# A change to a kernel

A Trainium2 kernel in Tile for eight cores. Each change is traced through the code before it is run; then its result is given, and at the end why.

## The inputs

From the reference program:

~~~python
kernel_name = 'mk_decoder_postln_d1_seqx_r8_dc769d'
~~~

The reference program's inputs, by name, type and shape, before any split over the cores:

~~~text
x: bfloat16 [2, 512, 128]
ctx_1024: bfloat16 [2, 32, 128]
L0_attn_ln1_w: bfloat16 [128]
L0_attn_ln1_b: bfloat16 [128]
L0_attn_q_w: bfloat16 [128, 128]
L0_attn_q_b: bfloat16 [128]
L0_attn_k_w: bfloat16 [128, 128]
L0_attn_k_b: bfloat16 [128]
L0_attn_v_w: bfloat16 [128, 128]
L0_attn_v_b: bfloat16 [128]
L0_attn_o_w: bfloat16 [128, 128]
L0_attn_o_b: bfloat16 [128]
L0_attn_ln2_w: bfloat16 [128]
L0_attn_ln2_b: bfloat16 [128]
L0_attn_fc_w: bfloat16 [512, 128]
L0_attn_fc_b: bfloat16 [512]
L0_attn_proj_w: bfloat16 [128, 512]
L0_attn_proj_b: bfloat16 [128]
L0_xattn_Wq: bfloat16 [128, 128]
L0_xattn_bq: bfloat16 [128]
L0_xattn_Wk: bfloat16 [128, 128]
L0_xattn_bk: bfloat16 [128]
L0_xattn_Wv: bfloat16 [128, 128]
L0_xattn_bv: bfloat16 [128]
L0_ffn_w_g: bfloat16 [128, 8]
L0_ffn_c_fc: bfloat16 [8, 128, 512]
L0_ffn_c_proj: bfloat16 [8, 512, 128]
~~~

## The kernel

This version passes the check below.

~~~python
from contextlib import ExitStack
import numpy as np
import ml_dtypes
import concourse.bass as bass
from concourse import mybir
BF = mybir.dt.bfloat16
F32 = mybir.dt.float32
ALU = mybir.AluOpType
ACT = mybir.ActivationFunctionType
AX = mybir.AxisListType
EPS = 1e-5
CAP = 320.0
SCALE = float(1.0 / np.sqrt(128.0))
def input_shard_spec():
    return {
        "x": ("core_a", ("core_b", "hbm"), None),
        "ctx_1024": ("core_a", None, None),
    }
FILL = (11, 3, 1, 5, 0, 0, 0, 0, 0, 0, 0, 0, 5, 8, 5, 6, 1, 16, 5, 9, 4, 5, 0)
RFC, RO, RP, RBK, RBV, RVB, RONE = 0, 4, 5, 6, 7, 8, 32
def _consts():
    bf = ml_dtypes.bfloat16
    p = np.arange(128)
    h, d = p // 8, p % 8
    same_h = h[:, None] == h[None, :]
    picks = np.zeros((128, 2))
    picks[[RVB + 1, RONE], 0] = 1.0
    picks[[RVB + 2, RONE], 1] = 1.0
    first = np.concatenate([np.eye(128), d[:, None] == d[None, :], picks], axis=1)
    collect = np.stack([same_h & (d[None, :] == e) for e in range(8)], axis=1)
    upper = p[:, None] < p[None, :]
    eight = np.broadcast_to(p[:, None] < 8, (128, 128))
    center = np.eye(128) - 1.0 / 128
    second = np.concatenate([same_h, collect.reshape(128, 1024), center, upper, eight], axis=1)
    before = np.zeros((8, 128, 128))
    for r in range(8):
        before[r, :r, :] = 1.0
    as_bf = lambda a: np.ascontiguousarray(a.astype(np.float32).astype(bf))
    return as_bf(first), as_bf(second), as_bf(before.reshape(1024, 128))
def kernel(tc, ins, outs):
    with tc.manual_schedule():
        _body(tc, ins, outs)
def _body(tc, ins, outs):
    nc = tc.nc
    out = outs[0]
    first_np, second_np, before_np = _consts()
    c_first = nc.inline_tensor(first_np, name="c_first")
    c_second = nc.inline_tensor(second_np, name="c_second")
    c_before = nc.inline_tensor(before_np, name="c_before")
    groups = [list(range(8))]
    with (
        tc.sbuf_pool(name="w", bufs=1) as W,
        tc.sbuf_pool(name="s", bufs=1) as S,
        tc.tile_pool(name="ps", bufs=1, space=bass.MemoryType.PSUM) as P,
        ExitStack() as stack,
    ):
        def psum(bank, shape, dt=F32, name=None):
            return P.tile(shape, dt, name=name or f"ps{bank}", tag=f"b{bank}")
        nc.scalar.preload_act_table_set("natural_log_exp_and_others")
        ones = W.tile([128, 128], BF, name="ones")
        nc.vector.memset(ones[:], 1.0)
        junk = [psum(0, [128, 512], name="junk")]
        fill = iter(FILL)
        def warm(width=128):
            for _ in range(next(fill)):
                nc.tensor.matmul(junk[0][:, 512 - width : 512], lhsT=ones[:], rhs=ones[:, 0:1].to_broadcast([128, width]), start=True, stop=True)
        def load(name, shape, src, eng=None, dt=BF):
            t = W.tile(shape, dt, name=name)
            (eng or nc.sync).dma_start(out=t[:], in_=src)
            return t
        qkvb, rows, rows2 = (W.tile([128, 128], BF, name=n) for n in ("qkvb", "rows", "rows2"))
        nc.vector.memset(qkvb[:], 0.0)
        nc.vector.memset(qkvb[RONE : RONE + 1, :], 1.0)
        nc.vector.memset(rows[:], 0.0)
        nc.vector.memset(rows2[:], 0.0)
        def row(tile, i, key):
            nc.sync.dma_start(out=tile[i : i + 1, :], in_=ins[key][None, :])
        col = lambda k: ins[k][:].rearrange("(p o) -> p o", o=1)
        x_sb = load("x_sb", [128, 128], ins["x"][0, :, :])
        wq = load("wq", [128, 128], ins["L0_attn_q_w"][:, :], nc.gpsimd)
        first = load("first", [128, 258], c_first[:, :])
        wv = load("wv", [128, 128], ins["L0_attn_v_w"][:, :])
        ln1 = W.tile([128, 2], BF, name="ln1")
        nc.gpsimd.dma_start(out=ln1[:, 0:1], in_=col("L0_attn_ln1_w"))
        wk = load("wk", [128, 128], ins["L0_attn_k_w"][:, :])
        nc.gpsimd.dma_start(out=ln1[:, 1:2], in_=col("L0_attn_ln1_b"))
        row(qkvb, RVB, "L0_attn_v_b")
        row(qkvb, RVB + 1, "L0_attn_k_b")
        row(qkvb, RVB + 2, "L0_attn_q_b")
        fcw = load("fcw", [128, 4, 128], ins["L0_attn_fc_w"].rearrange("(j f) c -> f j c", j=4))
        second = load("second", [128, 1536], c_second[:, :])
        wo = load("wo", [128, 128], ins["L0_attn_o_w"][:, :])
        prw = load("prw", [128, 4, 128], ins["L0_attn_proj_w"].rearrange("c (j f) -> c j f", j=4))
        row(rows, RO, "L0_attn_o_b")
        nc.sync.dma_start(out=rows[RFC : RFC + 4, :], in_=ins["L0_attn_fc_b"][:].rearrange("(j f) -> j f", j=4))
        ln2 = W.tile([128, 2], BF, name="ln2")
        nc.sync.dma_start(out=ln2[:, 0:1], in_=col("L0_attn_ln2_w"))
        nc.sync.dma_start(out=ln2[:, 1:2], in_=col("L0_attn_ln2_b"))
        row(rows, RP, "L0_attn_proj_b")
        cfc, cpr = [], []
        def load_cfc(i):
            cfc.append(load(f"cfc{i}", [128, 4, 512], ins["L0_ffn_c_fc"][4 * i : 4 * i + 4, :, :].rearrange("e d f -> d e f")))
        load_cfc(0)
        ctx = load("ctx", [32, 128], ins["ctx_1024"][0, :, :])
        xwq = load("xwq", [128, 128], ins["L0_xattn_Wq"][:, :])
        xwk = load("xwk", [128, 128], ins["L0_xattn_Wk"][:, :])
        row(rows2, RBK, "L0_xattn_bk")
        row(rows2, RBV, "L0_xattn_bv")
        bq = load("bq", [128, 1], col("L0_xattn_bq"))
        load_cfc(1)
        xwv = load("xwv", [128, 128], ins["L0_xattn_Wv"][:, :])
        wg = load("wg", [128, 8], ins["L0_ffn_w_g"][:, :])
        pid = nc.sync.partition_id()
        before = load("before", [128, 128], c_before[bass.ds(pid * 128, 128), :])
        for i in range(8):
            cpr.append(load(f"cpr{i}", [128, 4, 128], ins["L0_ffn_c_proj"][i, :, :].rearrange("(j f) c -> f j c", j=4)))
        ident, dmat = first[:, 0:128], first[:, 128:256]
        same_h = second[:, 0:128]
        collect = second[:, 128:1152].rearrange("p (e j) -> p e j", e=8)
        center, upper, eight = second[:, 1152:1280], second[:, 1280:1408], second[:, 1408:1536]
        st = W.tile([128, 9], F32, name="st")
        nc.vector.memset(st[:, 6:8], 0.0)
        nc.vector.memset(st[:, 8:9], 128.0 * EPS)
        mhalf = W.tile([128, 1], F32, name="mhalf")
        nc.vector.memset(mhalf[:], -0.5)
        pexp = W.tile([128, 128], BF, name="pexp")
        nc.vector.memset(pexp[:], 0.0)
        vx = W.tile([128, 128], BF, name="vx")
        nc.vector.memset(vx[:], 0.0)
        allc = W.tile([128, 16], BF, name="allc")
        nc.vector.memset(allc[:], 0.0)
        def pick(i, n=128):
            return ident[:, i : i + 1].to_broadcast([128, n])
        def pick1(i):
            return first[:, 256 + i : 257 + i].to_broadcast([128, 128])
        def mm(out, lhsT, rhs, start=False, stop=False, **kw):
            nc.tensor.matmul(out, lhsT=lhsT, rhs=rhs, start=start, stop=stop, **kw)
        def stats(src, name, on_pool=False):
            nc.vector.bn_stats(out=st[:, 0:6], in_=src)
            mv = S.tile([128, 2], F32, name=name + "_mv")
            nc.vector.bn_aggr(out=mv[:], in_=st[:])
            rs = S.tile([128, 1], F32, name=name + "_rs")
            if on_pool:
                nc.gpsimd.tensor_tensor(out=rs[:], in0=mv[:, 1:2], in1=mhalf[:], op=ALU.pow)
            else:
                ln = S.tile([128, 1], F32, name=name + "_ln")
                nc.scalar.activation(out=ln[:], in_=mv[:, 1:2], func=ACT.Ln)
                nc.scalar.activation(out=rs[:], in_=ln[:], func=ACT.Exp, scale=-0.5)
            return mv, rs
        def centered(src, mv, name):
            xc = S.tile([128, 128], F32, name=name)
            nc.vector.tensor_scalar(out=xc[:], in0=src, scalar1=mv[:, 0:1], scalar2=None, op0=ALU.subtract)
            return xc
        def scaled(xc, rs, name, dt=BF):
            o = S.tile([128, 128], dt, name=name)
            nc.vector.tensor_scalar(out=o[:], in0=xc[:], scalar1=rs[:, 0:1], scalar2=None, op0=ALU.mult)
            return o
        every = W.tile([128, 1024], BF, name="every")
        cc = stack.enter_context(tc.collective(replica_groups=groups, shared_outs=[allc[:], every[:]], sems=2))
        warm(256)
        warm()
        spread = W.tile([128, 8, 128], BF, name="spread")
        nc.gpsimd.tensor_copy(
            spread[:].rearrange("p e (h d) -> p e h d", d=8),
            ident.rearrange("p (h e o) -> p e h o", e=8, o=1).to_broadcast([128, 8, 16, 8]),
        )
        mv1, rs1 = stats(x_sb[:], "ln1")
        xc1 = centered(x_sb[:], mv1, "xc1")
        xn = scaled(xc1, rs1, "xn")
        wtp = psum(6, [128, 3, 128], BF)
        wT = W.tile([128, 3, 128], BF, name="wT")
        nc.tensor.transpose(wtp[:, 0, :], wv[:], ident)
        nc.tensor.transpose(wtp[:, 2, :], wq[:], ident)
        nc.tensor.transpose(wtp[:, 1, :], wk[:], ident)
        nc.scalar.copy(wT[:], wtp[:])
        warm()
        tp = psum(1, [128, 128], BF)
        nc.tensor.transpose(tp[:], xn[:], ident)
        xnT = S.tile([128, 128], BF, name="xnT")
        nc.vector.tensor_scalar(out=xnT[:], in0=tp[:], scalar1=ln1[:, 0:1], scalar2=ln1[:, 1:2], op0=ALU.mult, op1=ALU.add)
        v_ps, ka, kb, qa, qb = psum(2, [128, 128]), psum(3, [128, 128]), psum(6, [128, 128]), psum(7, [128, 128]), psum(1, [128, 128])
        warm()
        mm(v_ps[:], qkvb[:], pick(RVB), start=True)
        mm(v_ps[:], wT[:, 0, :], xnT[:], stop=True)
        def project(out, j, bias):
            mm(out[:], wT[:, j, :], xnT[:], start=True)
            mm(out[:], qkvb[:], bias, stop=True)
        project(ka, 1, pick(RVB + 1))
        project(kb, 1, pick1(0))
        vT = S.tile([128, 128], BF, name="vT")
        nc.vector.tensor_copy(vT[:], v_ps[:])
        vr = [psum(4, [128, 4, 128]), psum(5, [128, 4, 128])]
        warm()
        for e in range(4):
            mm(vr[0][:, e, :], spread[:, e, :], vT[:], start=True, stop=True)
        project(qa, 2, pick(RVB + 2))
        for e in range(4, 8):
            mm(vr[1][:, e - 4, :], spread[:, e, :], vT[:], start=True, stop=True)
        project(qb, 2, pick1(1))
        def feature(ya, yb, name):
            ex = S.tile([128, 128], F32, name=name + "_ex")
            nc.scalar.activation(out=ex[:], in_=ya[:], func=ACT.Exp)
            f = S.tile([128, 1, 128], BF, name=name)
            nc.vector.scalar_tensor_tensor(out=f[:, 0, :], in0=ex[:], scalar=1.0, in1=yb[:], op0=ALU.min, op1=ALU.max)
            return f
        def product(out, a, f, n):
            nc.vector.tensor_tensor(out=out, in0=a, in1=f[:].to_broadcast([128, n, 128]), op=ALU.mult)
        fk = feature(ka, kb, "fk")
        pr = S.tile([128, 8, 128], BF, name="pr")
        product(pr[:, 0:4, :], vr[0][:], fk, 4)
        ks = psum(2, [128, 128])
        warm()
        mm(ks[:], dmat, fk[:, 0, :], start=True, stop=True)
        fq = feature(qa, qb, "fq")
        vs = S.tile([128, 4, 128], BF, name="vs")
        nc.scalar.copy(vs[:], vr[1][:])
        kv0, kv1, kv2 = psum(3, [128, 4, 128]), psum(6, [128, 2, 128]), psum(7, [128, 2, 128])
        ftp = psum(0, [128, 4, 128], BF)
        for j in range(4):
            nc.tensor.transpose(ftp[:, j, :], fcw[:, j, :], ident)
        warm()
        mm(kv0[:], dmat, pr[:, 0:4, :], start=True, stop=True)
        product(pr[:, 4:8, :], vs[:], fk, 4)
        fcT = W.tile([128, 4, 128], BF, name="fcT")
        nc.scalar.copy(fcT[:], ftp[:])
        wtp2 = psum(4, [128, 2, 128], BF)
        nc.tensor.transpose(wtp2[:, 0, :], wo[:], ident)
        warm()
        mm(kv1[:], dmat, pr[:, 4:6, :], start=True, stop=True)
        mm(kv2[:], dmat, pr[:, 6:8, :], start=True, stop=True)
        rd = S.tile([128, 128], BF, name="rd")
        nc.vector.tensor_tensor(out=rd[:], in0=ks[:], in1=fq[:, 0, :], op=ALU.mult)
        kvs = S.tile([128, 2, 128], BF, name="kvs")
        nc.scalar.copy(kvs[:], kv1[:])
        rr = S.tile([128, 8, 128], BF, name="rr")
        product(rr[:, 0:4, :], kv0[:], fq, 4)
        den = psum(1, [128, 128])
        warm()
        mm(den[:], same_h, rd[:], start=True, stop=True)
        lden = S.tile([128, 128], F32, name="lden")
        nc.scalar.activation(out=lden[:], in_=den[:], func=ACT.Ln)
        rden = S.tile([128, 128], F32, name="rden")
        nc.scalar.activation(out=rden[:], in_=lden[:], func=ACT.Exp, scale=-1.0)
        product(rr[:, 6:8, :], kv2[:], fq, 2)
        product(rr[:, 4:6, :], kvs[:], fq, 2)
        woT = W.tile([128, 128], BF, name="woT")
        nc.scalar.copy(woT[:], wtp2[:, 0, :])
        ptp = psum(5, [128, 4, 128], BF)
        for j in range(4):
            nc.tensor.transpose(ptp[:, j, :], prw[:, j, :], ident)
        prT = W.tile([128, 4, 128], BF, name="prT")
        nc.scalar.copy(prT[:], ptp[:])
        at = psum(2, [128, 128])
        warm()
        for e in (0, 1, 2, 3):
            mm(at[:], collect[:, e, :], rr[:, e, :], start=(e == 0))
        x1, y1, y1T = psum(3, [128, 128]), psum(6, [128, 128]), psum(7, [128, 128])
        mm(x1[:], ident, x_sb[:], start=True)
        mm(x1[:], pick(RO), rows[:])
        warm()
        for e in (6, 7, 4, 5):
            mm(at[:], collect[:, e, :], rr[:, e, :], stop=(e == 5))
        for acc, l, r in ((y1, ident, x_sb[:]), (y1T, x_sb[:], ident)):
            mm(acc[:], l, r, start=True)
            mm(acc[:], l, r)
        atT = S.tile([128, 128], BF, name="atT")
        nc.vector.tensor_tensor(out=atT[:], in0=at[:], in1=rden[:], op=ALU.mult)
        hp = psum(1, [128, 4, 128])
        for j in range(4):
            mm(hp[:, j, :], rows[:], pick(RFC + j), start=(j == 0), skip_group_check=True)
        warm()
        mm(x1[:], atT[:], woT[:], stop=True)
        mm(y1[:], atT[:], woT[:])
        mm(y1T[:], woT[:], atT[:])
        mv2, rs2 = stats(x1[:], "ln2")
        nc.scalar.preload_act_table_set("gelu_and_others")
        xc2 = centered(x1[:], mv2, "xc2")
        for i in (RO, RP):
            mm(y1[:], pick(i), rows[:])
            mm(y1T[:], rows[:], pick(i))
        ctp = psum(4, [128, 32], BF)
        nc.tensor.transpose(ctp[:], ctx[:], ident[0:32, 0:32])
        ctxT = W.tile([128, 32], BF, name="ctxT")
        nc.vector.tensor_copy(ctxT[:], ctp[:])
        side = psum(5, [128, 512], name="side")
        mm(side[:, 0:128], xwq[:], center, start=True, stop=True)
        xn2 = scaled(xc2, rs2, "xn2")
        wqc = W.tile([128, 128], BF, name="wqc")
        nc.vector.tensor_copy(wqc[:], side[:, 0:128])
        junk[0] = psum(0, [128, 512], name="junk")
        warm()
        tp2 = psum(2, [128, 128], BF)
        nc.tensor.transpose(tp2[:], xn2[:], ident)
        xn2T = S.tile([128, 128], BF, name="xn2T")
        nc.vector.tensor_scalar(out=xn2T[:], in0=tp2[:], scalar1=ln2[:, 0:1], scalar2=ln2[:, 1:2], op0=ALU.mult, op1=ALU.add)
        warm()
        for j in range(4):
            mm(hp[:, j, :], fcT[:, j, :], xn2T[:], stop=(j == 3), skip_group_check=True)
        hT = S.tile([128, 4, 128], BF, name="hT")
        nc.scalar.activation(out=hT[:], in_=hp[:], func=ACT.Gelu)
        nc.scalar.preload_act_table_set("natural_log_exp_and_others")
        mm(side[:, 128:160], xwk[:], ctxT[:], start=True)
        mm(side[:, 128:160], rows2[:], pick(RBK, 32), stop=True)
        kT = W.tile([128, 32], BF, name="kT")
        nc.vector.tensor_copy(kT[:], side[:, 128:160])
        warm()
        mm(side[:, 160:192], wqc[:], kT[:], start=True, stop=True)
        mm(side[:, 192:224], bq[:].to_broadcast([128, 128]), kT[:], start=True, stop=True)
        gm = W.tile([128, 32], BF, name="gm")
        brep = W.tile([128, 32], F32, name="brep")
        nc.vector.tensor_scalar(out=gm[:], in0=side[:, 160:192], scalar1=SCALE, scalar2=None, op0=ALU.mult)
        nc.vector.tensor_scalar(out=brep[:], in0=side[:, 192:224], scalar1=SCALE, scalar2=None, op0=ALU.mult)
        warm()
        for j in range(4):
            mm(y1[:], hT[:, j, :], prT[:, j, :], stop=(j == 3))
        for j in range(4):
            mm(y1T[:], prT[:, j, :], hT[:, j, :], stop=(j == 3))
        mva, rsa = stats(y1[:], "lna", on_pool=True)
        y1Ts = S.tile([128, 128], BF, name="y1Ts")
        nc.vector.tensor_copy(y1Ts[:], y1T[:])
        mm(side[0:32, 224:352], ctxT[:], xwv[:], start=True)
        mm(side[0:32, 224:352], pick(RBV, 32), rows2[:], stop=True)
        mm(side[:, 352:360], ones[:], wg[:], start=True, stop=True)
        warm()
        sc = psum(2, [128, 32])
        mm(sc[:], y1Ts[:], gm[:], start=True, stop=True)
        nsg = W.tile([128, 8], F32, name="nsg")
        nc.scalar.copy(vx[0:32, :], side[0:32, 224:352])
        nc.scalar.mul(nsg[:], side[:, 352:360], -1.0)
        sb = S.tile([128, 32], F32, name="sb")
        nc.vector.scalar_tensor_tensor(out=sb[:], in0=sc[:], scalar=rsa[:, 0:1], in1=brep[:], op0=ALU.mult, op1=ALU.add)
        nmx = S.tile([128, 1], F32, name="nmx")
        nc.vector.tensor_reduce(out=nmx[:], in_=sb[:], axis=AX.X, op=ALU.max, negate=True)
        z = S.tile([128, 128], F32, name="z")
        nc.vector.tensor_scalar(out=z[:], in0=y1[:], scalar1=mva[:, 0:1], scalar2=rsa[:, 0:1], op0=ALU.subtract, op1=ALU.mult)
        ssum = S.tile([128, 1], F32, name="ssum")
        nc.scalar.activation(out=pexp[:, 0:32], in_=sb[:], func=ACT.Exp, bias=nmx[:], accum_out=ssum[:])
        rsum = S.tile([128, 1], F32, name="rsum")
        nc.vector.reciprocal(rsum[:], ssum[:])
        warm()
        tpb = psum(2, [128, 128], BF)
        nc.tensor.transpose(tpb[:], pexp[:], ident)
        pT = S.tile([128, 128], BF, name="pT")
        nc.vector.tensor_copy(pT[:], tpb[:])
        av = psum(4, [128, 128])
        warm()
        mm(av[:], pT[:], vx[:], start=True, stop=True)
        y2 = S.tile([128, 128], F32, name="y2")
        nc.vector.scalar_tensor_tensor(out=y2[:], in0=av[:], scalar=rsum[:, 0:1], in1=z[:], op0=ALU.mult, op1=ALU.add)
        y2b = S.tile([128, 128], BF, name="y2b")
        nc.scalar.copy(y2b[:], y2[:])
        mvb, rsb = stats(y2[:], "lnb")
        nc.scalar.preload_act_table_set("gelu_and_others")
        yc = centered(y2[:], mvb, "yc")
        warm()
        tpr = psum(7, [128, 128], BF)
        nc.tensor.transpose(tpr[:], y2b[:], ident)
        y2T = S.tile([128, 128], BF, name="y2T")
        nc.vector.tensor_copy(y2T[:], tpr[:])
        lg = psum(7, [128, 8])
        warm()
        mm(lg[:], y2T[:], wg[:], start=True, stop=True)
        ub = scaled(yc, rsb, "ub")
        lgs = S.tile([128, 1, 8], F32, name="lgs")
        nc.vector.scalar_tensor_tensor(out=lgs[:, 0, :], in0=nsg[:], scalar=mvb[:, 0:1], in1=lg[:], op0=ALU.mult, op1=ALU.add)
        tpu = psum(2, [128, 128], BF)
        warm()
        nc.tensor.transpose(tpu[:], ub[:], ident)
        m8 = S.tile([128, 8, 1], F32, name="m8")
        nc.vector.max(out=m8[:, :, 0], in_=lgs[:, 0, :])
        uT = S.tile([128, 128], BF, name="uT")
        nc.vector.tensor_copy(uT[:], tpu[:])
        msk = S.tile([128, 2, 8], BF, name="msk")
        nc.vector.tensor_tensor(out=msk[:], in0=lgs[:].to_broadcast([128, 2, 8]), in1=m8[:, 0:2, :].to_broadcast([128, 2, 8]), op=ALU.is_equal)
        mskf = msk[:].rearrange("p a b -> p (a b)")
        dl = S.tile([128, 1], F32, name="dl")
        nc.vector.tensor_scalar(out=dl[:], in0=m8[:, 0, :], scalar1=m8[:, 1, :], scalar2=rsb[:, 0:1], op0=ALU.subtract, op1=ALU.mult)
        th = S.tile([128, 1], F32, name="th")
        nc.scalar.activation(out=th[:], in_=dl[:], func=ACT.Tanh, scale=0.5)
        h2 = [None] * 8
        def up(e):
            t = psum((4, 5, 6)[e % 3], [128, 4, 128])
            for j in range(4):
                mm(t[:, j, :], cfc[e // 4][:, e % 4, 128 * j : 128 * j + 128], uT[:], start=True, stop=True)
            h2[e] = S.tile([128, 4, 128], BF, name=f"h2_{e}")
            nc.scalar.activation(out=h2[e][:], in_=t[:], func=ACT.Gelu)
        ye = [None] * 8
        def down(e):
            ye[e] = psum((1, 2, 7, 0)[e % 4], [128, 128])
            for j in range(4):
                mm(ye[e][:], h2[e][:, j, :], cpr[e][:, j, :], start=(j == 0), stop=(j == 3))
        warm()
        up(0)
        cnt = psum(7, [128, 16])
        mm(cnt[:], ones[:], mskf, start=True, stop=True)
        cnts = S.tile([1, 16], BF, name="cnts")
        nc.vector.tensor_copy(cnts[:], cnt[0:1, :])
        inc = cc.remote_dma_broadcast_einops(allc[0:8, :], cnts[:], remote_sem=cc.sems[0], repeat="R p f -> S (R p) f")
        cc.wait_inc(cc.sems[0], inc, acquire=[allc[:]])
        rk = psum(3, [128, 16])
        mm(rk[:], upper, mskf, start=True)
        up(1)
        u = scaled(yc, rsb, "u", F32)
        pp = S.tile([128, 2, 1], F32, name="pp")
        nc.vector.tensor_scalar(out=pp[:, 0, :], in0=th[:], scalar1=0.5, scalar2=0.5, op0=ALU.mult, op1=ALU.add)
        nc.vector.tensor_scalar(out=pp[:, 1, :], in0=th[:], scalar1=-0.5, scalar2=0.5, op0=ALU.mult, op1=ALU.add)
        wp = S.tile([128, 2, 8], F32, name="wp")
        nc.vector.tensor_tensor(out=wp[:], in0=msk[:], in1=pp[:].to_broadcast([128, 2, 8]), op=ALU.mult)
        acc = [u, None]
        def combine(e):
            nacc = S.tile([128, 128], F32, name=f"acc{e}")
            prev = acc[e % len(acc)]
            if prev is None:
                nc.vector.tensor_scalar(out=nacc[:], in0=ye[e][:], scalar1=we[:, e : e + 1], scalar2=None, op0=ALU.mult)
            else:
                nc.vector.scalar_tensor_tensor(out=nacc[:], in0=ye[e][:], scalar=we[:, e : e + 1], in1=prev[:], op0=ALU.mult, op1=ALU.add)
            acc[e % len(acc)] = nacc
        up(2)
        down(0)
        mm(rk[:], before[:], allc[:])
        mm(rk[:, 8:16], eight, allc[:, 0:8], stop=True)
        up(3)
        down(1)
        wkp = S.tile([128, 16], F32, name="wkp")
        nc.vector.scalar_tensor_tensor(out=wkp[:], in0=rk[:], scalar=CAP, in1=wp[:].rearrange("p a b -> p (a b)"), op0=ALU.is_lt, op1=ALU.mult)
        we = S.tile([128, 8], F32, name="we")
        nc.vector.tensor_tensor(out=we[:], in0=wkp[:, 0:8], in1=wkp[:, 8:16], op=ALU.add)
        up(4)
        down(2)
        up(5)
        combine(0)
        combine(1)
        down(3)
        up(6)
        combine(2)
        down(4)
        up(7)
        nc.scalar.preload_act_table_set("natural_log_exp_and_others")
        combine(3)
        down(5)
        combine(4)
        down(6)
        combine(5)
        both = S.tile([128, 128], F32, name="both")
        nc.vector.tensor_tensor(out=both[:], in0=acc[0][:], in1=acc[1][:], op=ALU.add)
        acc = [both]
        down(7)
        combine(6)
        combine(7)
        acc = acc[0]
        mvc, rsc = stats(acc[:], "lnc")
        ac = centered(acc[:], mvc, "ac")
        fin = scaled(ac, rsc, "fin")
        inc = cc.remote_dma_broadcast_einops(every[:], fin[:], remote_sem=cc.sems[1], repeat="R (a b) f -> S (R a) (b f)", sizes=dict(b=8))
        cc.wait_inc(cc.sems[1], inc, acquire=[every[:]])
        nc.sync.dma_start(out=out.rearrange("b (p k) c -> (b p) (k c)", k=8), in_=every[:])
~~~

## The check

Each version is built for the chip and then run in the instruction-level simulator with its race detector on. The run must end, and the outputs must be finite and agree with the reference within bounds. A version can fail by a data race, a semaphore race, a deadlock, NaN or inf, wrong values, a read of memory that it has not written, or a refusal by the build. The simulator fills memory that was never written with NaN and refuses most reads of bytes that still belong to an earlier tile. Tile gives a tile its slot at its first write; tiles of one tag take their slots in the order in which the code first writes them, while other ready work may be reordered; a deadlock over slots is found when the kernel is built.

## Change 1, to the kernel above

~~~diff
--- before.py
+++ after.py
@@ -3,6 +3,8 @@
 import ml_dtypes
 import concourse.bass as bass
 from concourse import mybir
+from concourse.kernels.custom_comms.operand import DstId, remote_transfer
+from concourse.libnrt import PhysicalAddress, get_dma_mask_from_physical, logical_to_physical_core_id
 BF = mybir.dt.bfloat16
 F32 = mybir.dt.float32
 ALU = mybir.AluOpType
@@ -28,7 +30,8 @@
     picks[[RVB + 2, RONE], 1] = 1.0
     first = np.concatenate([np.eye(128), d[:, None] == d[None, :], picks], axis=1)
     collect = np.stack([same_h & (d[None, :] == e) for e in range(8)], axis=1)
-    upper = p[:, None] < p[None, :]
+    token = 8 * (p % 16) + p // 16
+    upper = token[:, None] < token[None, :]
     eight = np.broadcast_to(p[:, None] < 8, (128, 128))
     center = np.eye(128) - 1.0 / 128
     second = np.concatenate([same_h, collect.reshape(128, 1024), center, upper, eight], axis=1)
@@ -37,6 +40,9 @@
         before[r, :r, :] = 1.0
     as_bf = lambda a: np.ascontiguousarray(a.astype(np.float32).astype(bf))
     return as_bf(first), as_bf(second), as_bf(before.reshape(1024, 128))
+def _route(root, phys, node):
+    to = logical_to_physical_core_id(root, node, trn_type="TRN2")
+    return PhysicalAddress.from_phys(to), get_dma_mask_from_physical(phys, to)
 def kernel(tc, ins, outs):
     with tc.manual_schedule():
         _body(tc, ins, outs)
@@ -76,7 +82,8 @@
         def row(tile, i, key):
             nc.sync.dma_start(out=tile[i : i + 1, :], in_=ins[key][None, :])
         col = lambda k: ins[k][:].rearrange("(p o) -> p o", o=1)
-        x_sb = load("x_sb", [128, 128], ins["x"][0, :, :])
+        x_sb = W.tile([128, 128], BF, name="x_sb")
+        nc.sync.dma_start(out=x_sb[:], in_=ins["x"][0, :, :].rearrange("(a b) f -> b a f", b=8))
         wq = load("wq", [128, 128], ins["L0_attn_q_w"][:, :], nc.gpsimd)
         first = load("first", [128, 258], c_first[:, :])
         wv = load("wv", [128, 128], ins["L0_attn_v_w"][:, :])
@@ -156,6 +163,7 @@
             nc.vector.tensor_scalar(out=o[:], in0=xc[:], scalar1=rs[:, 0:1], scalar2=None, op0=ALU.mult)
             return o
         every = W.tile([128, 1024], BF, name="every")
+        nc.vector.memset(every[:], 0.0)
         cc = stack.enter_context(tc.collective(replica_groups=groups, shared_outs=[allc[:], every[:]], sems=2))
         warm(256)
         warm()
@@ -451,6 +459,25 @@
         mvc, rsc = stats(acc[:], "lnc")
         ac = centered(acc[:], mvc, "ac")
         fin = scaled(ac, rsc, "fin")
-        inc = cc.remote_dma_broadcast_einops(every[:], fin[:], remote_sem=cc.sems[1], repeat="R (a b) f -> S (R a) (b f)", sizes=dict(b=8))
-        cc.wait_inc(cc.sems[1], inc, acquire=[every[:]])
+        for arm in tc.SwitchCoreId([mybir.EngineType.Pool], n=256):
+            rank = arm.logical % 8
+            root, mask = _route(arm.logical - rank, arm.pa.phys, arm.node_id_4)
+            engines = [e for e in range(16) if mask >> e & 1]
+            share = len(engines) // 8
+            cc.remote_dma_fused(
+                [
+                    remote_transfer(
+                        dst_ids=[DstId(rid=root.rid, pnc=root.pnc)],
+                        dma_engine_mask=sum(1 << e for e in engines[b * share : (b + 1) * share]),
+                        remote_sem=cc.sems[1].sem,
+                        src=fin[16 * b : 16 * b + 16, :],
+                        dst=every[16 * rank : 16 * rank + 16, 128 * b : 128 * b + 128],
+                    )
+                    for b in range(8)
+                ]
+            )
+            if rank == 0:
+                base = arm.logical
+                sent = sum(_route(base, logical_to_physical_core_id(base + r, arm.node_id_4, trn_type="TRN2"), arm.node_id_4)[1].bit_count() for r in range(8))
+                cc.wait_inc(cc.sems[1], sent, acquire=[every[:]])
         nc.sync.dma_start(out=out.rearrange("b (p k) c -> (b p) (k c)", k=8), in_=every[:])
~~~

### Trace

1. The diff, hunk by hunk.
 - Imports: `DstId`, `remote_transfer`, `PhysicalAddress`, the mask helper and the logical-to-physical helper.
 - `upper`: same [128,128] constant, now ordered by `token = 8 * (p % 16) + p // 16`.
 - `_route`: a Python helper giving the destination address and a DMA engine mask.
 - `x_sb`: same tile, loaded through `"(a b) f -> b a f"` with b=8.
 - `every`: a Vector memset to 0.0 before the collective context.
 - Tail: the broadcast of `fin` becomes a per-core switch on Pool with eight transfers to the group's root. `cc.wait_inc` on `cc.sems[1]` runs only where `rank == 0`. The output DMA is unchanged.

2. Token order in `x_sb`. The source has 128 rows split as a=16, b=8, row = 8a+b, and it is walked b first. The destination rows run 0..127, so partition p = 16b+a.
 - p=0: token 0. p=1: token 8. p=15: token 120.
 - p=16: token 1. p=70 (b=4, a=6): token 52. p=127 (b=7, a=15): token 127.
 The formula in `_consts` gives p=70: 8*6+4 = 52, and p=127: 120+7 = 127. The two agree.

3. Is the operand pair of that DMA legal? The destination is [128,128] and the source is [8,16,128]. Both hold 16384 elements and the last run is 128 contiguous bf16. The SBUF side steps partitions through dim 0 only, which is the form the Trainium skill's DMA page requires, and the three-dimensional side is in DRAM. Whether the builder wants equal ranks is not shown in the printed lines. The bytes are well defined, but a small build risk stays open here.

4. Does anything between `x_sb` and `fin` depend on partition order? `stats`, `centered` and `scaled` work per partition. The transposes move tokens to columns. `dmat`, `same_h` and `collect` contract over features, and the tokens stay in the free dimension. `mm(x1[:], ident, x_sb[:], start=True)` keeps the row order. The cross attention reads `ctx`, whose load is unchanged. Token order therefore enters only at the routing ranks.

5. The routing ranks. `mm(rk[:], upper, mskf, start=True)` computes rk[q] = sum over p of upper[p,q]*msk[p]. With the new `upper`, it counts the tokens whose index is lower than q's. For q=1 (token 8) it counts tokens 0..7, which sit at partitions 0, 16, ..., 112. `cnt` sums all partitions, so `allc` is the same under any order. `before` masks whole cores and `eight` adds the first-choice totals. Entries are 0 or 1, exact in bf16. The capacity decision is as before.

6. Placement in `every`. Transfer b sends `fin[16 * b : 16 * b + 16, :]` to `every[16 * rank : 16 * rank + 16, 128 * b : 128 * b + 128]`.
 - rank 0, b=0: partitions 0..15, tokens 8a, to rows 0..15, columns 0..127.
 - rank 3, b=4: partitions 64..79, tokens 8a+4, to rows 48..63, columns 512..639.
 - rank 7, b=7: partitions 112..127, tokens 8a+7, to rows 112..127, columns 896..1023.
 The output view `"b (p k) c -> (b p) (k c)"` with k=8 makes row 16*rank+a, columns 128b.. the token 8a+b of core `rank`. Each matches. Eight ranks times eight blocks fill 128 x 1024 with no overlap and nothing past the edge.

7. Semaphore count. Each arm lists the set bits of its mask and takes `share = len(engines) // 8`. With 16 bits, share is 2 and the eight transfers use 16 engines. With 8 bits, share is 1 and they use 8. The root waits for the sum of `bit_count()` over r = 0..7, for example 128 with full masks. Senders and waiter agree when each count is a multiple of 8. A 12-bit mask would use only 8 engines and leave the wait short, and a mask under 8 bits would give an empty engine set. The helper's body is not printed. The 16 partition rows divide by 1 and by 2, so each share can carry its part.

8. Are the masks the same on both sides? The sender uses `arm.pa.phys`; the root uses `logical_to_physical_core_id(base + r, ...)` for the same core. The destination in both is the root, since `base = arm.logical` when rank is 0. The same function of the same pair gives the same count.

9. Can a remote write reach root's `every` before its memset? The memset sits on Vector ahead of `cc`, which names `every[:]` in `shared_outs`, the way `allc` is also cleared first. A second chain holds: the root's `nc.vector.tensor_copy(cnts[:], cnt[0:1, :])` comes after the memset on Vector's strict FIFO. Its broadcast must then arrive at a sender, whose `cc.wait_inc(cc.sems[0], inc, acquire=[allc[:]])` precedes routing, `combine` and `fin`. The DRAIN warning about small reads of a predecessor's tail does not matter for this pair, which is the memset and a remote write and not a same-engine read.

10. The read side. On the root, the wait acquires `every[:]` inside the arm, and the final `nc.sync.dma_start` reads `every` after the switch; conditional bodies are scheduled as a unit. On ranks 1..7 nothing arrives in `every`, and the output DMA reads the memset's zeros, so no unwritten byte is read. The sender's `fin` is the last S tile, so no later tile reuses its slot.

11. Does a zero output on ranks 1..7 count as wrong? Before the change every core wrote the full result, and now only the root does. The rule for which core's `out` is compared is not printed. The memset makes the other cores' output finite and defined. A comparison on all eight cores would give wrong values there.

12. Other neighbours. `every` already had its tile, so SBUF does not grow. The memset is one extra Vector instruction before `stats`, touching no PSUM bank. The waits on `cc.sems[0]` are untouched, and `cc.sems[1]` has one `wait_inc`, in the root's arm, whose count is the total of all the senders' increments, so no smaller set of increments can meet it.

13. Weighing. Permutation, ranks, placement and counts agree. The riskiest new access is the remote write into root's `every`; it is closed by the collective entry and by the `allc` exchange. What stays open is whether the non-root outputs are compared, then the mask sizes and the DMA shape. The forecast is a pass, with wrong values as the nearest alternative.

Verdict before the run: it passes the check (chance of passing: 67 in 100).

### Result

The version passed the check.

## Why change 1 passed

A near version read memory that it had not written, or went out of bounds:

~~~text
concourse.bass_interp.WorkerFailure: Worker process crashed during simulation: 2 (exit code 1), 3 (exit code 1), 4 (exit code 1), 5 (exit code 1), 6 (exit code 1), 7 (exit code 1), 8 (exit code 1)
Worker 2 raised RuntimeError: Attempt to read data for sbuf tensor every_195 (id: 43) accessed memory that's uninitialized
(The other workers' errors are in this exception's `raised`, and on stderr.)
~~~

From that version to this one:

~~~diff
--- before.py
+++ after.py
@@ -164,4 +164,5 @@
             return o
         every = W.tile([128, 1024], BF, name="every")
+        nc.vector.memset(every[:], 0.0)
         cc = stack.enter_context(tc.collective(replica_groups=groups, shared_outs=[allc[:], every[:]], sems=2))
         warm(256)
~~~

The place most likely to break is the output DMA on ranks 1 to 7. After the change every transfer is routed to `root` and `cc.wait_inc(cc.sems[1], sent, acquire=[every[:]])` stands under `if rank == 0:`, so no peer writes a non-root core's `every`. Yet all cores run `nc.sync.dma_start(..., in_=every[:])`. The line that keeps this defined is `nc.vector.memset(every[:], 0.0)`. The near version differs only by lacking it: workers 2 to 8 crashed, and worker 2 reports a read of sbuf tensor `every_195` that is "uninitialized". Seven failing workers match the seven non-root ranks. The deciding rule, that a read needs earlier written bytes, comes from the check and the message.

On the root, 8 ranks times 8 blocks of 16 rows by 128 columns fill `every`. `wait_inc` itself holds no engine; it makes this core's later reads and writes of the buffers in `acquire=` wait, and a dependent after the join waits for the largest total over the arms, so the output DMA waits for `sent`. Token order agrees too: partition 16b+a holds token 8a+b in the load, in `upper` and in the placement. In the passing kernel the broadcast wrote `every` on every core, so no memset was needed.

On a chip. No chip run of this version is shown, and a pass in the simulator leaves that open.

The trace in hindsight. Step 10 decided it: the DMA on ranks 1 to 7 "reads the memset's zeros", which the near run confirms by its absence. Steps 2, 5 and 6 recount correctly (p=70 is token 52; rank 3, b=4 lands in rows 48 to 63, columns 512 to 639). The pass settles three doubts: the DMA shape of step 3, the mask sizes of step 7, whose helper bodies are not printed, and step 11's unprinted rule on which core's output is compared; likely only the root's counts, or the zeros would differ. Step 10's reliance on the arm's wait reaching the later DMA was left to conditional scheduling; the join's largest total is what carries it.

To carry over. When an all-core broadcast becomes a send to one root, check on each other core who writes the destination buffer before an unconditional read of it, and that the root's announced total reaches a reader placed after the switch.
